# A change to a kernel

A Trainium2 kernel in Tile for eight cores. Each change is traced through the code before it is run; then its result is given, and at the end why.

## The reference

~~~python
import numpy as np
import jax
import jax.numpy as jnp
def _softmax(x, axis=-1):
    return jax.nn.softmax(x, axis=axis)
def _gelu(x):
    return jax.nn.gelu(x, approximate=True)
def _silu(x):
    return jax.nn.silu(x)
def _sigmoid(x):
    return jax.nn.sigmoid(x)
def _layernorm(x, axis=-1, eps=1e-05):
    m = jnp.mean(x, axis=axis, keepdims=True)
    v = jnp.var(x, axis=axis, keepdims=True)
    return (x - m) / jnp.sqrt(v + eps)
def _scatter_add(tgt, idx, src, axis=0):
    return tgt.at[idx].add(src)
def _segment_sum(src, seg, n):
    return jax.ops.segment_sum(src, seg, n)
kernel_name = 'mk_recurrent_d1_jaxref_r8_dbb3de'
def setup_float32(seed: int=0):
    np.random.seed(seed)
    _w = jnp.asarray
    def _L0_attn_setup():
        import jax, jax.numpy as jnp
        import numpy as np
        D_MODEL, NUM_HEADS, D_HEAD, SEQ, BATCH = (128, 16, 64, 512, 1)
        key = jax.random.key(0)
        ks = jax.random.split(key, 5)
        scale = 1.0 / np.sqrt(D_MODEL)
        x = jax.random.normal(ks[0], (BATCH, SEQ, D_MODEL), dtype=jnp.float32)
        W_K = jax.random.normal(ks[1], (NUM_HEADS, D_HEAD, D_MODEL), dtype=jnp.float32) * scale
        W_Q = jax.random.normal(ks[2], (NUM_HEADS, D_HEAD, D_MODEL), dtype=jnp.float32) * scale
        W_V = jax.random.normal(ks[3], (NUM_HEADS, D_HEAD, D_MODEL), dtype=jnp.float32) * scale
        W_O = jax.random.normal(ks[4], (D_MODEL, NUM_HEADS * D_HEAD), dtype=jnp.float32) * scale
        return {'x': x, 'W_K': W_K, 'W_Q': W_Q, 'W_V': W_V, 'W_O': W_O}
    _L0_attn_in = _L0_attn_setup()
    def _L0_ffn_setup():
        import jax, jax.numpy as jnp
        import numpy as np
        HIDDEN = 128
        INTER = 512
        key = jax.random.key(0)
        k1, k2, k3, k4, k5 = jax.random.split(key, 5)
        hidden_states = jax.random.normal(k1, (4, 256, HIDDEN), dtype=jnp.float32)
        W1 = jax.random.normal(k2, (HIDDEN, INTER), dtype=jnp.float32) * (1.0 / np.sqrt(HIDDEN))
        b1 = jax.random.normal(k3, (INTER,), dtype=jnp.float32) * 0.02
        W2 = jax.random.normal(k4, (INTER, HIDDEN), dtype=jnp.float32) * (1.0 / np.sqrt(INTER))
        b2 = jax.random.normal(k5, (HIDDEN,), dtype=jnp.float32) * 0.02
        return {'hidden_states': hidden_states, 'W1': W1, 'b1': b1, 'W2': W2, 'b2': b2}
    _L0_ffn_in = _L0_ffn_setup()
    _d = {'L0_attn_x': _L0_attn_in['x'], 'L0_attn_W_K': _L0_attn_in['W_K'], 'L0_attn_W_Q': _L0_attn_in['W_Q'], 'L0_attn_W_V': _L0_attn_in['W_V'], 'L0_attn_W_O': _L0_attn_in['W_O'], 'L0_ffn_W1': _L0_ffn_in['W1'], 'L0_ffn_b1': _L0_ffn_in['b1'], 'L0_ffn_W2': _L0_ffn_in['W2'], 'L0_ffn_b2': _L0_ffn_in['b2']}
    _x0 = _d['L0_attn_x']
    _d['L0_attn_x'] = jax.random.normal(jax.random.fold_in(jax.random.key(0), 1), (4, 1024, 128), dtype=_x0.dtype)
    del _x0
    return _d
def reference_float32(L0_attn_x, L0_attn_W_K, L0_attn_W_Q, L0_attn_W_V, L0_attn_W_O, L0_ffn_W1, L0_ffn_b1, L0_ffn_W2, L0_ffn_b2):
    def _L0_attn_ref(x, W_K, W_Q, W_V, W_O):
        import jax, jax.numpy as jnp
        import numpy as np
        D_MODEL, NUM_HEADS, D_HEAD, SEQ, BATCH = (128, 16, 64, 512, 1)
        B, S, D = x.shape
        d_head = W_K.shape[1]
        k = jnp.einsum('ihd,bpd->biph', W_K, x)
        q = jnp.einsum('ihd,bpd->biph', W_Q, x)
        v = jnp.einsum('ihd,bpd->biph', W_V, x)
        scores = jnp.einsum('biph,biqh->biqp', k, q)
        mask = jnp.tril(jnp.ones((S, S), dtype=x.dtype))
        scores_masked = jnp.tril(scores) - 10000000000.0 * (1.0 - mask)
        attn = jax.nn.softmax(scores_masked / np.sqrt(d_head), axis=-1)
        z = jnp.einsum('biph,biqp->biqh', v, attn)
        z_flat = jnp.transpose(z, (0, 2, 1, 3)).reshape(B, S, -1)
        out = jnp.einsum('df,bqf->bqd', W_O, z_flat)
        return out
    def _L0_ffn_ref(hidden_states, W1, b1, W2, b2):
        import jax, jax.numpy as jnp
        import numpy as np
        HIDDEN = 128
        INTER = 512
        h = jax.nn.relu(jnp.einsum('bsh,hi->bsi', hidden_states, W1) + b1)
        return jnp.einsum('bsi,ih->bsh', h, W2) + b2
    x = L0_attn_x
    xn = _layernorm(x, axis=-1)
    s = _L0_attn_ref(xn, L0_attn_W_K, L0_attn_W_Q, L0_attn_W_V, L0_attn_W_O)
    g = _silu(_L0_ffn_ref(xn, L0_ffn_W1, L0_ffn_b1, L0_ffn_W2, L0_ffn_b2))
    x = x + s * g
    return x
_drawn_inputs = setup_float32
def setup_float32(seed=0):
    import zlib
    import numpy as np
    out = dict(_drawn_inputs(seed))
    spreads = {}
    factors = {'L0_ffn_b1': 8.0, 'L0_ffn_b2': 8.0}
    for name, (base, spread) in spreads.items():
        noise = np.random.default_rng([zlib.crc32(name.encode()), seed]).standard_normal(out[name].shape)
        drawn = base * np.exp(spread * noise) if base else spread * noise
        out[name] = jnp.asarray(drawn.astype(out[name].dtype))
    for name, factor in factors.items():
        out[name] = (out[name] * factor).astype(out[name].dtype)
    return out
def setup_inputs():
    return {k: jnp.asarray(v).astype(jnp.bfloat16) for k, v in setup_float32(0).items()}
def reference(**inputs):
    out = reference_float32(**{k: v.astype(jnp.float32) for k, v in inputs.items()})
    return jax.tree.map(lambda v: v.astype(jnp.bfloat16), out)
~~~

## The kernel

This version passes the check below.

~~~python
import contextlib
import concourse.bass as bass
from concourse import mybir
from concourse.masks import make_identity
BF = mybir.dt.bfloat16
F32 = mybir.dt.float32
ACTF = mybir.ActivationFunctionType
ALU = mybir.AluOpType
ET = mybir.EngineType
def input_shard_spec():
    return {
        "L0_attn_x": (("core_a", "core_b"), None, None),
        "L0_attn_W_K": ("hbm", None, None),
        "L0_attn_W_Q": ("hbm", None, None),
        "L0_attn_W_V": ("hbm", None, None),
        "L0_attn_W_O": (None, "hbm"),
    }
def kernel(tc, ins, outs):
    nc = tc.nc
    x, out = ins["L0_attn_x"], outs[0]
    psum = bass.MemoryType.PSUM
    with (
        contextlib.ExitStack() as ctx,
        tc.tile_pool(name="const", bufs=1) as cp,
        tc.tile_pool(name="work", bufs=2) as wp,
        tc.tile_pool(name="pt", bufs=14) as ptp,
        tc.tile_pool(name="ps_s", bufs=2, space=psum) as ps_s,
        tc.tile_pool(name="ps_z", bufs=2, space=psum) as ps_z,
        tc.tile_pool(name="ps_m", bufs=2, space=psum) as ps_m,
        tc.manual_schedule(engines={ET.PE, ET.Activation, ET.DVE, ET.Pool}),
    ):
        every = [cp.tile([128, 8, 258 if jj == 3 else 256], BF, name=f"every{jj}") for jj in range(4)]
        minet = [cp.tile([128, 258 if jj == 3 else 256], BF, name=f"mine{jj}") for jj in range(4)]
        geve = cp.tile([128, 8, 512], BF, name="geve")
        pid = nc.gpsimd.partition_id()
        cc = ctx.enter_context(
            tc.collective(replica_groups=[list(range(8))], shared_outs=[e[:] for e in every] + [geve[:]], sems=5)
        )
        xs = cp.tile([128, 4, 2, 128], BF, name="xs")
        xv = x[0].rearrange("(j p t) d -> p j t d", p=128, t=2)
        wq = cp.tile([128, 4, 128], BF, name="wq")
        wk = cp.tile([128, 4, 128], BF, name="wk")
        wv = cp.tile([128, 4, 128], BF, name="wv")
        wo = cp.tile([128, 4, 128], BF, name="wo")
        w1 = cp.tile([128, 4, 128], BF, name="w1")
        w2 = cp.tile([128, 4, 128], BF, name="w2")
        b1 = cp.tile([128, 4], BF, name="b1")
        b2 = cp.tile([128, 128], BF, name="b2")
        def wview(name):
            return ins[name][:, :, :].rearrange("n h d -> (n h) d").rearrange("(c p) d -> p c d", p=128)
        wkv, wqv, wvv = wview("L0_attn_W_K"), wview("L0_attn_W_Q"), wview("L0_attn_W_V")
        nc.sync.dma_start(out=xs[:, 0], in_=xv[:, 0])
        nc.sync.dma_start(out=xs[:, 1], in_=xv[:, 1])
        nc.sync.dma_start(out=wk[:, 0], in_=wkv[:, 0])
        nc.sync.dma_start(out=wq[:, 0], in_=wqv[:, 0])
        nc.sync.dma_start(out=xs[:, 2], in_=xv[:, 2])
        nc.sync.dma_start(out=wv[:, 0], in_=wvv[:, 0])
        nc.sync.dma_start(out=xs[:, 3], in_=xv[:, 3])
        for w, v in ((wk, wkv), (wq, wqv), (wv, wvv)):
            nc.sync.dma_start(out=w[:, 1:4], in_=v[:, 1:4])
        nc.sync.dma_start(out=w1[:], in_=ins["L0_ffn_W1"][:, :].rearrange("h (c i) -> h c i", c=4))
        with nc.allow_non_contiguous_dma("small bias loads"):
            nc.sync.dma_start(out=b1[:], in_=ins["L0_ffn_b1"][:].rearrange("(c i) -> i c", c=4))
            nc.sync.dma_start(out=b2[:], in_=ins["L0_ffn_b2"][:].partition_broadcast(128))
        nc.sync.dma_start(out=w2[:], in_=ins["L0_ffn_W2"][:, :].rearrange("(c i) h -> i c h", c=4))
        nc.sync.dma_start(out=wo[:], in_=ins["L0_attn_W_O"][:, :].rearrange("d (c f) -> d c f", c=4))
        eps = cp.tile([128, 1], F32, name="eps")
        nc.vector.memset(eps[:], 1e-5)
        wz = cp.tile([128, 512], BF, name="wz")
        nc.vector.memset(wz[:], 0.0)
        ident = cp.tile([128, 128], BF, name="ident")
        make_identity(nc, ident[:])
        va = cp.tile([128, 8, 8, 65], BF, name="va")
        nc.gpsimd.memset(va[:, :, :, 64:65], 1.0)
        mv = cp.tile([128, 4, 2, 2], F32, name="mv")
        vpe = cp.tile([128, 4, 2], F32, name="vpe")
        cst = cp.tile([128, 3, 4, 2], F32, name="cst")
        nc.gpsimd.memset(cst[:, 0], 1e-5)
        nc.gpsimd.memset(cst[:, 1], -0.5)
        nc.gpsimd.memset(cst[:, 2], -1.0)
        rstd = cp.tile([128, 4, 2], F32, name="rstd")
        xn = cp.tile([128, 4, 2, 128], BF, name="xn")
        xh = cp.tile([128, 4, 2, 128], F32, name="xh")
        def ln_bn(j):
            sts = []
            for t in range(2):
                st = wp.tile([128, 6], F32, name="st", bufs=8)
                nc.vector.bn_stats(out=st[:], in_=xs[:, j, t])
                sts.append(st)
            return sts
        def ln_aggr(j, sts):
            for t in range(2):
                nc.vector.bn_aggr(out=mv[:, j, t], in_=sts[t][:])
        def ln_stat(j):
            ln_aggr(j, ln_bn(j))
        def ln_rstd(a, b):
            nc.gpsimd.tensor_tensor(out=vpe[:, a:b], in0=mv[:, a:b, :, 1], in1=cst[:, 0, a:b], op=ALU.add)
            nc.gpsimd.tensor_tensor(out=rstd[:, a:b], in0=vpe[:, a:b], in1=cst[:, 1, a:b], op=ALU.pow)
        def ln_sqrt(j):
            nc.scalar.activation(vpe[:, j : j + 1], mv[:, j : j + 1, :, 1], ACTF.Sqrt, bias=eps[:])
        def ln_recip(j):
            nc.vector.reciprocal(rstd[:, j : j + 1], vpe[:, j : j + 1])
        nb = cp.tile([128, 4, 2], F32, name="nb")
        def ln_norm_act(j):
            nc.gpsimd.tensor_tensor(out=nb[:, j], in0=mv[:, j, :, 0], in1=rstd[:, j], op=ALU.mult)
            nc.gpsimd.tensor_tensor(out=nb[:, j], in0=nb[:, j], in1=cst[:, 2, j], op=ALU.mult)
            for t in range(2):
                nc.scalar.activation(
                    xn[:, j, t], xs[:, j, t], ACTF.Identity, bias=nb[:, j, t : t + 1], scale=rstd[:, j, t : t + 1]
                )
        def ln_norm(j, eng):
            for t in range(2):
                eng.tensor_scalar(
                    out=xn[:, j, t], in0=xs[:, j, t], scalar1=mv[:, j, t, 0:1], scalar2=rstd[:, j, t : t + 1],
                    op0=ALU.subtract, op1=ALU.mult,
                )
        wkT = cp.tile([128, 4, 128], BF, name="wkT")
        wqT = cp.tile([128, 4, 128], BF, name="wqT")
        wvT = cp.tile([128, 4, 128], BF, name="wvT")
        woT = cp.tile([128, 4, 128], BF, name="woT")
        late = []
        def flush():
            while late:
                late.pop(0)()
        def evict(engine, dst, src):
            if engine == "act":
                nc.scalar.copy(dst, src)
            else:
                nc.vector.tensor_copy(dst, src)
                flush()
        gate = cp.tile([128, 4], F32, name="gate")
        def wktrans():
            p = ps_m.tile([128, 3, 128], BF, name="wktp", tag="m")
            for c in range(1, 4):
                nc.tensor.transpose(p[:, c - 1], wk[:, c], ident[:])
            nc.vector.tensor_tensor(
                out=wkT[:, 1:4], in0=p[:], in1=gate[:, 1:4].unsqueeze(2).to_broadcast([128, 3, 128]), op=ALU.mult
            )
        def wtrans(jobs):
            n = sum(b - a for _, _, a, b, _, _ in jobs)
            p = ps_m.tile([128, n, 128], BF, name="wtp", tag="m")
            o = 0
            for src, dst, a, b, scale, engine in jobs:
                for c in range(a, b):
                    nc.tensor.transpose(p[:, o + c - a], src[:, c], ident[:])
                o += b - a
            o = 0
            for src, dst, a, b, scale, engine in jobs:
                if engine == "act":
                    nc.scalar.activation(dst[:, a:b], p[:, o : o + b - a], ACTF.Copy, scale=scale)
                else:
                    nc.vector.tensor_scalar(
                        out=dst[:, a:b], in0=p[:, o : o + b - a], scalar1=scale, scalar2=None, op0=ALU.mult
                    )
                o += b - a
        xnT = cp.tile([128, 1024], BF, name="xnT")
        kq = cp.tile([128, 4, 2, 1024], BF, name="kq")
        def xtrans(jj):
            p = ps_m.tile([128, 2, 128], BF, name="xtp", tag="m")
            for t in range(2):
                nc.tensor.transpose(p[:, t], xn[:, jj, t], ident[:])
            nc.vector.tensor_copy(
                xnT[:, jj * 256 : jj * 256 + 256].rearrange("d (p t) -> d t p", t=2), p[:]
            )
        def kqp(c, jj, e1="dve", e2="dve"):
            p = ps_m.tile([128, 2, 256], F32, name="kqp", tag="m")
            cols = slice(jj * 256, jj * 256 + 256)
            for k, w in enumerate((wkT, wqT)):
                nc.tensor.matmul(p[:, k], w[:, c], xnT[:, cols], start=(k == 0), stop=(k == 1), skip_group_check=True)
            if c == 0:
                nc.vector.tensor_scalar(
                    out=kq[:, c, :, cols], in0=p[:], scalar1=gate[:, 0:1], scalar2=None, op0=ALU.mult
                )
                flush()
            elif e1 == e2:
                evict(e1, kq[:, c, :, cols], p[:])
            else:
                evict(e1, kq[:, c, 0, cols], p[:, 0])
                evict(e2, kq[:, c, 1, cols], p[:, 1])
        def v0(jj, engine):
            p = ps_m.tile([128, 2, 128], F32, name="v0p", tag="m")
            for t in range(2):
                kt = 2 * jj + t
                nc.tensor.matmul(
                    p[:, t], xnT[:, kt * 128 : kt * 128 + 128], wvT[:, 0],
                    start=(t == 0), stop=(t == 1), skip_group_check=True,
                )
            evict(engine, va[:, 2 * jj : 2 * jj + 2, 0:2, 0:64], p[:].rearrange("p t (h e) -> p t h e", h=2))
        def vproj(c, half, engine="dve"):
            p = ps_m.tile([128, 4, 128], F32, name="vp", tag="m")
            for i in range(4):
                kt = 4 * half + i
                nc.tensor.matmul(
                    p[:, i], xnT[:, kt * 128 : kt * 128 + 128], wvT[:, c],
                    start=(i == 0), stop=(i == 3), skip_group_check=True,
                )
            evict(
                engine, va[:, 4 * half : 4 * half + 4, 2 * c : 2 * c + 2, 0:64],
                p[:].rearrange("p k (h e) -> p k h e", h=2),
            )
        avg = cp.tile([128, 128], BF, name="avg")
        nc.gpsimd.memset(avg[:], 1.0 / 128.0)
        xnh = cp.tile([128, 512], BF, name="xnh")
        hT = cp.tile([128, 4, 512], BF, name="hT")
        gm = cp.tile([128, 512], BF, name="gm")
        g = cp.tile([128, 2, 512], BF, name="g")
        def ffn_x():
            nc.gpsimd.tensor_copy(out=xnh[:], in_=xnT[:, bass.ds((pid % 2) * 512, 512)])
        def ffn_h(k):
            p = ps_m.tile([128, 512], F32, name="hp", tag="m")
            nc.tensor.matmul(p[:], w1[:, k], xnh[:], start=True, stop=True)
            nc.vector.tensor_scalar(
                out=hT[:, k], in0=p[:], scalar1=b1[:, k : k + 1], scalar2=0.0, op0=ALU.add, op1=ALU.max
            )
            flush()
        def ffn_y(jl):
            p = ps_m.tile([128, 2, 128], F32, name="yp", tag="m")
            nc.tensor.matmul(
                p[:], avg[:], b2[:].unsqueeze(1).to_broadcast([128, 2, 128]), start=True, stop=False, skip_group_check=True
            )
            for t in range(2):
                for k in range(4):
                    hv = hT[:, k, jl * 256 : jl * 256 + 256].rearrange("i (p t) -> i t p", t=2)
                    nc.tensor.matmul(
                        p[:, t], hv[:, t], w2[:, k], start=False, stop=(t == 1 and k == 3), skip_group_check=True
                    )
            th = wp.tile([128, 2, 128], F32, name="th")
            nc.scalar.activation(th[:], p[:], ACTF.Tanh, scale=0.5)
            nc.vector.scalar_tensor_tensor(
                out=gm[:, jl * 256 : jl * 256 + 256].rearrange("p (t d) -> p t d", t=2), in0=th[:], scalar=1.0,
                in1=p[:], op0=ALU.add, op1=ALU.mult,
            )
            flush()
        def g_send():
            inc = cc.remote_dma_broadcast_einops(geve[:], gm[:], remote_sem=cc.sems[4], repeat="R p f -> S p R f")
            cc.wait_inc(cc.sems[4], inc, acquire=[geve[:]])
        def g_take():
            nc.gpsimd.tensor_copy(out=g[:], in_=geve[:, bass.ds((pid // 2) * 2, 2), :])
        units = []
        for c in range(3):
            for jj in range(4):
                units.append((jj, c, [2 * jj, 2 * jj + 1], True))
                for k in range(0, 2 * jj, 2):
                    units.append((jj, c, [k, k + 1], False))
        D = lambda jj: (jj, 3, [2 * jj, 2 * jj + 1], True)
        O = lambda jj, k: (jj, 3, [k, k + 1], False)
        units += [D(2), D(1), D(0), O(2, 0), O(2, 2), O(1, 0), D(3), O(3, 0), O(3, 2), O(3, 4)]
        n = len(units)
        avseq = []
        for c in range(4):
            for jj in range(4) if c < 3 else (0, 2, 1, 3):
                grp = [u for u in range(n) if units[u][0] == jj and units[u][1] == c]
                if c < 3:
                    grp = grp[1:] + grp[:1]
                elif jj == 3:
                    grp = grp[1:3] + grp[:1] + grp[3:]
                for i, u in enumerate(grp):
                    avseq.append((u, i == 0, i == len(grp) - 1))
        pts = {}
        one = cp.tile([128, 128], BF, name="one")
        nc.gpsimd.memset(one[:], 1.0)
        onef = cp.tile([128, 128], F32, name="onef")
        nc.gpsimd.memset(onef[:], 1.0)
        def scores(u):
            jj, c, kts, diag = units[u]
            p = ps_s.tile([128, 2, 512], F32, name="sp", tag="s")
            for i, kt in enumerate(kts):
                q0 = 128 if (diag and i == 1) else 0
                w = 256 - q0
                for hh in range(2):
                    rows = slice(hh * 64, hh * 64 + 64)
                    nc.tensor.matmul(
                        p[:, hh, i * 256 : i * 256 + w],
                        kq[rows, c, 0, kt * 128 : kt * 128 + 128],
                        kq[rows, c, 1, jj * 256 + q0 : jj * 256 + 256],
                        start=(i == 0), stop=(i == 1), skip_group_check=True,
                    )
            pt = ptp.tile([128, 2, 512], BF, name="pt")
            w = 384 if diag else 512
            nc.scalar.activation(pt[:, :, 0:w], p[:, :, 0:w], ACTF.Exp, scale=0.125)
            pts[u] = pt
            if u > 3:
                mask(u)
        def mask(u):
            pt = pts[u]
            if units[u][3]:
                v = pt[:].rearrange("p h (s q) -> p h s q", s=2)[:, :, :, 0:128]
                nc.gpsimd.affine_select(
                    out=v, in_=v, pattern=[[0, 2], [0, 2], [1, 128]], compare_op=ALU.is_ge, fill=0.0,
                    base=0, channel_multiplier=-1,
                )
        cur = {}
        rden = cp.tile([128, 4, 4, 2, 2], F32, name="rden")
        zsb = {}
        ztb = {}
        ok = cp.tile([128, 64], F32, name="ok")
        gok = cp.tile([128, 1], F32, name="gok")
        def certify():
            r = rden[:].rearrange("p c j t h -> p (c j t h)")
            nc.vector.tensor_scalar(out=ok[:], in0=r, scalar1=1e-30, scalar2=gok[:], op0=ALU.is_ge, op1=ALU.mult)
            nc.vector.scalar_tensor_tensor(out=ok[:], in0=r, scalar=1e30, in1=ok[:], op0=ALU.is_le, op1=ALU.mult)
            nc.vector.tensor_reduce(out=minet[3][:, 256:257], in_=ok[:], op=ALU.min, axis=mybir.AxisListType.X)
            nc.vector.tensor_copy(minet[3][:, 257:258], minet[3][:, 256:257])
        ga = cp.tile([128, 2, 4, 128], BF, name="ga")
        gq = cp.tile([128, 4], F32, name="gq")
        def gate_a(a, b):
            p = ps_s.tile([128, 2, 512], F32, name="gap", tag="s")
            for c in range(a, b):
                for hh in range(2):
                    rows = slice(hh * 64, hh * 64 + 64)
                    nc.tensor.matmul(
                        p[:, hh, (c - a) * 128 : (c - a) * 128 + 128], wq[rows, c], wk[rows, c],
                        start=(c == a), stop=(c == b - 1), skip_group_check=True,
                    )
            nc.scalar.copy(
                ga[:, :, a:b], p[:, :, 0 : (b - a) * 128].rearrange("p h (c e) -> p h c e", e=128)
            )
        def gate_b(c):
            p = ps_m.tile([128, 2, 128], F32, name="gbp", tag="m")
            for hh in range(2):
                nc.tensor.matmul(
                    p[:, hh], ga[:, hh, c], ga[:, hh, c], start=(hh == 0), stop=(hh == 1), skip_group_check=True
                )
            junk = wp.tile([128, 2, 128], F32, name="gjunk")
            nc.scalar.activation(junk[:], p[:], ACTF.Square, accum_out=gq[:, c : c + 1])
        def gate_c(a, b):
            p = ps_m.tile([128, 4], F32, name="gcp", tag="m")
            nc.tensor.matmul(p[:, a:b], onef[:], gq[:, a:b], start=True, stop=True)
            nc.vector.tensor_scalar(
                out=gate[:, a:b], in0=p[:, a:b], scalar1=400.0, scalar2=None, op0=ALU.is_le
            )
        def gate_all():
            nc.vector.tensor_reduce(out=gok[:], in_=gate[:], op=ALU.min, axis=mybir.AxisListType.X)
        def av(u, first, last):
            jj, c, kts, diag = units[u]
            if first:
                cur["z"] = ps_z.tile([128, 2, 2, 65], F32, name="zp", tag="z")
            z = cur["z"]
            pt = pts.pop(u)
            st = first
            for i, kt in enumerate(kts):
                for hh in range(2):
                    for t in range(2):
                        if diag and i == 1:
                            if t == 0:
                                continue
                            lhs = pt[:, hh, 256:384]
                        else:
                            lhs = pt[:, hh, i * 256 + t * 128 : i * 256 + t * 128 + 128]
                        nc.tensor.matmul(
                            z[:, t, hh], lhs, va[:, kt, 2 * c + hh], start=st, stop=last and i == 1,
                            skip_group_check=True,
                        )
                        st = False
            if last:
                if c not in zsb:
                    zsb[c] = wp.tile([128, 4, 2, 2, 64], BF, name="zs")
                r = rden[:, c, jj]
                nc.vector.reciprocal(r, z[:, :, :, 64])
                if c == 3 and jj == 3:
                    certify()
                late.append(
                    lambda: nc.vector.tensor_tensor(
                        out=zsb[c][:, jj], in0=z[:, :, :, 0:64],
                        in1=r.unsqueeze(3).to_broadcast([128, 2, 2, 64]), op=ALU.mult,
                    )
                )
        def ztrans(c, a, b):
            flush()
            if c not in ztb:
                ztb[c] = cp.tile([128, 4, 256], BF, name=f"zt{c}")
            p = ps_m.tile([128, b - a, 2, 128], BF, name="ztp", tag="m")
            for jj in range(a, b):
                for t in range(2):
                    nc.tensor.transpose(p[:, jj - a, t], zsb[c][:, jj, t].rearrange("p h e -> p (h e)"), ident[:])
            nc.vector.tensor_copy(ztb[c][:, a:b], p[:].rearrange("p j t q -> p j (t q)"))
        sems = list(cc.sems)
        ops = {}
        def outproj_a(jj):
            p = ps_m.tile([128, 2, 128], F32, name="op", tag="m")
            ops[jj] = p
            for c in range(3):
                for t in range(2):
                    zv = ztb[c][:, jj].rearrange("f (p t) -> f t p", t=2)
                    nc.tensor.matmul(
                        p[:, t], zv[:, t], woT[:, c], start=(c == 0 and t == 0), stop=False, skip_group_check=True
                    )
        def outproj_b(jj, send=True):
            p = ops.pop(jj)
            for t in range(2):
                zv = ztb[3][:, jj].rearrange("f (p t) -> f t p", t=2)
                nc.tensor.matmul(p[:, t], zv[:, t], woT[:, 3], start=False, stop=(t == 1), skip_group_check=True)
            sg = wp.tile([128, 2, 128], F32, name="sg")
            nc.vector.tensor_tensor(
                out=sg[:], in0=p[:],
                in1=g[:, jj // 2, (jj % 2) * 256 : (jj % 2) * 256 + 256].rearrange("p (t d) -> p t d", t=2), op=ALU.mult,
            )
            mine = minet[jj]
            nc.vector.tensor_tensor(
                out=mine[:, 0:256].rearrange("p (t d) -> p t d", t=2), in0=sg[:], in1=xh[:, jj], op=ALU.add
            )
            if not send:
                return
            inc = cc.remote_dma_broadcast_einops(every[jj][:], mine[:], remote_sem=sems[jj], repeat="R p f -> S p R f")
            cc.wait_inc(sems[jj], inc, acquire=[every[jj][:]])
        def finish(jj):
            ob = wp.tile([128, 4, 256], BF, name="ob", bufs=4)
            ev = every[jj][:, :, 0:256].rearrange("p (b h) f -> p b h f", h=2)
            ov = out[:, jj * 256 : jj * 256 + 256, :].rearrange("b (p t) d -> p b (t d)", t=2)
            for h in ((slice(0, 2), slice(2, 4)) if jj == 3 else (slice(0, 4),)):
                nc.vector.tensor_tensor(out=ob[:, h], in0=ev[:, h, 0], in1=ev[:, h, 1], op=ALU.add)
                nc.sync.dma_start(out=ov[:, h], in_=ob[:, h])
        warm = ps_z.tile([128, 512], F32, name="warm", tag="z")
        def dummy(k):
            for _ in range(k):
                nc.tensor.matmul(warm[:], wz[:, 0:128], wz[:], start=True, stop=True)
        dummy(7)
        ln_stat(0)
        ln_sqrt(0)
        st1 = ln_bn(1)
        ln_recip(0)
        ln_aggr(1, st1)
        ln_sqrt(1)
        ln_norm(0, nc.vector)
        ln_recip(1)
        gate_a(0, 1)
        wtrans([(wk, wkT, 0, 1, 1.0, "act"), (wq, wqT, 0, 1, 1.0, "act")])
        xtrans(0)
        gate_b(0)
        nc.scalar.preload_act_table_set("exp_and_others")
        ln_norm(1, nc.vector)
        dummy(1)
        gate_c(0, 1)
        kqp(0, 0)
        xtrans(1)
        wtrans([(wv, wvT, 0, 1, 1.0, "act")])
        st2 = ln_bn(2)
        scores(0)
        gate_a(1, 4)
        kqp(0, 1)
        ln_aggr(2, st2)
        ln_rstd(2, 3)
        ln_stat(3)
        v0(0, "dve")
        ln_norm(2, nc.vector)
        scores(1)
        ln_rstd(3, 4)
        scores(2)
        dummy(1)
        xtrans(2)
        ln_norm(3, nc.vector)
        kqp(0, 2)
        gate_b(1)
        gate_b(2)
        gate_b(3)
        wtrans([(wq, wqT, 1, 4, 1.0, "act")])
        xtrans(3)
        scores(3)
        gate_c(1, 4)
        wktrans()
        gate_all()
        v0(1, "dve")
        kqp(0, 3)
        scores(4)
        kqp(1, 0)
        for u in (0, 1, 2, 3):
            mask(u)
        ffn_x()
        nc.gpsimd.tensor_scalar(out=xh[:], in0=xs[:], scalar1=0.5, scalar2=0.0, op0=ALU.mult, op1=ALU.add)
        zq = []
        state = {"a": 0, "s": 5}
        F = [
            lambda: v0(2, "dve"), lambda: kqp(1, 1),
            lambda: wtrans([(wv, wvT, 1, 4, 1.0, "act"), (wo, woT, 0, 4, 0.5, "act")]),
            lambda: v0(3, "dve"), lambda: kqp(1, 2), lambda: vproj(1, 0),
            lambda: kqp(1, 3), lambda: vproj(1, 1),
            lambda: ffn_h(0), lambda: kqp(2, 0), lambda: ffn_h(1), lambda: kqp(2, 1), lambda: ffn_h(2),
            lambda: kqp(2, 2), lambda: ffn_h(3), lambda: kqp(2, 3), lambda: vproj(2, 0), lambda: vproj(2, 1),
            lambda: ffn_y(0), lambda: kqp(3, 0), lambda: ffn_y(1), lambda: kqp(3, 1), lambda: (kqp(3, 2), g_send()),
            lambda: kqp(3, 3), lambda: vproj(3, 0), lambda: (vproj(3, 1), g_take()),
        ]
        NF = [2, 3, 2, 2] + [2] * 9
        def pop():
            if F and state["f"] > 0:
                state["f"] -= 1
                F.pop(0)()
        while state["s"] < 31:
            lim = state["s"] - 2
            state["f"] = NF.pop(0) if NF else 0
            q, zq[:] = list(zq), []
            pop()
            k = 0
            while state["a"] < n and avseq[state["a"]][0] < lim and k < 2:
                u, first, last = avseq[state["a"]]
                av(u, first, last)
                state["a"] += 1
                k += 1
                if last:
                    zq.append(units[u][:2])
                if k == 1:
                    pop()
                    for jj, c in q:
                        if jj == 3:
                            ztrans(c, 0, 4)
                    q = []
            while F and state["f"] > 0:
                pop()
            flush()
            for _ in range(2):
                scores(state["s"])
                state["s"] += 1
        while F:
            pop() if state["f"] > 0 else F.pop(0)()
        todo = []
        fin = []
        def outb(jj):
            outproj_b(jj)
            fin.append(jj)
            if len(fin) > 2:
                finish(fin.pop(0))
        def step():
            if todo:
                todo.pop(0)()
        while state["a"] < n:
            s = state["s"]
            if s < n:
                scores(s)
                state["s"] += 1
            step()
            lim = s - 1 if s < n else n
            while state["a"] < n and avseq[state["a"]][0] < lim:
                u, first, last = avseq[state["a"]]
                av(u, first, last)
                state["a"] += 1
                if last:
                    flush()
                    jj, c = units[u][:2]
                    if c < 3:
                        if jj == 3:
                            todo.append(lambda c=c: ztrans(c, 0, 4))
                    else:
                        todo.append(lambda jj=jj: (ztrans(3, jj, jj + 1), outproj_a(jj)))
                        todo.append(lambda jj=jj: outb(jj))
            if len(todo) > 3:
                step()
        while todo:
            step()
        for jj in fin:
            finish(jj)
        fp = ps_m.tile([1, 8], F32, name="fp", tag="m")
        nc.tensor.matmul(fp[:], one[:, 0:1], every[3][:, :, 256], start=True, stop=True)
        fsum = cp.tile([1, 1], F32, name="fsum")
        nc.vector.tensor_reduce(out=fsum[:], in_=fp[:], op=ALU.add, axis=mybir.AxisListType.X)
        bad = cp.tile([1, 1], mybir.dt.int32, name="bad")
        nc.vector.tensor_scalar(out=bad[:], in0=fsum[:], scalar1=1023.5, scalar2=None, op0=ALU.is_lt)
        badv = nc.values_load(bad[0:1, 0:1], min_val=0, max_val=1)
        ctx.close()
        with tc.If(badv > 0):
            zf = cp.tile([128, 4, 8, 2, 64], BF, name="zf")
            tri = cp.tile([128, 1920], F32, name="tri")
            low = cp.tile([128, 1920], F32, name="low")
            nc.vector.memset(tri[:], 1.0)
            nc.gpsimd.affine_select(
                out=tri[:], in_=tri[:], pattern=[[-1, 1920]], compare_op=ALU.is_ge, fill=0.0, base=896,
                channel_multiplier=1,
            )
            nc.vector.tensor_scalar(out=low[:], in0=tri[:], scalar1=-1.0, scalar2=1e10, op0=ALU.add, op1=ALU.mult)
            kqh = cp.tile([64, 4, 2, 1024], BF, name="kqh")
            nc.sync.dma_start(out=kqh[:], in_=kq[64:128])
            with tc.For_i(0, 32) as it:
                c, qt = it // 8, it % 8
                for hh in range(2):
                    p = ps_s.tile([128, 1024], F32, name="fs", tag="s")
                    kv = (kqh[:] if hh else kq[0:64]).rearrange("r c k n -> r (c k n)")
                    for k0 in (0, 512):
                        nc.tensor.matmul(
                            p[:, k0 : k0 + 512], kv[:, bass.ds(c * 2048 + 1024 + qt * 128, 128)],
                            kv[:, bass.ds(c * 2048 + k0, 512)], start=True, stop=True,
                        )
                    sc = wp.tile([128, 1024], F32, name="fsc")
                    nc.vector.tensor_tensor(out=sc[:], in0=p[:], in1=tri[:, bass.ds(896 - qt * 128, 1024)], op=ALU.mult)
                    nc.vector.tensor_tensor(out=sc[:], in0=sc[:], in1=low[:, bass.ds(896 - qt * 128, 1024)], op=ALU.add)
                    mx = wp.tile([128, 1], F32, name="fmx")
                    nc.vector.tensor_reduce(out=mx[:], in_=sc[:], op=ALU.max, axis=mybir.AxisListType.X)
                    nc.vector.tensor_scalar(out=mx[:], in0=mx[:], scalar1=-0.125, scalar2=None, op0=ALU.mult)
                    pr = wp.tile([128, 1024], BF, name="fpr")
                    den = wp.tile([128, 1], F32, name="fden")
                    nc.scalar.activation(pr[:], sc[:], ACTF.Exp, bias=mx[:], scale=0.125, accum_out=den[:])
                    nc.vector.reciprocal(den[:], den[:])
                    tp = ps_m.tile([128, 8, 128], BF, name="ftp", tag="m")
                    for kt in range(8):
                        nc.tensor.transpose(tp[:, kt], pr[:, kt * 128 : kt * 128 + 128], ident[:])
                    pT = wp.tile([128, 8, 128], BF, name="fpT")
                    nc.vector.tensor_copy(pT[:], tp[:])
                    z = ps_z.tile([128, 64], F32, name="fz", tag="z")
                    for kt in range(8):
                        vv = va[:, kt].rearrange("p i e -> p (i e)")
                        nc.tensor.matmul(
                            z[:], pT[:, kt], vv[:, bass.ds((c * 2 + hh) * 65, 64)], start=(kt == 0), stop=(kt == 7)
                        )
                    zv = zf[:].rearrange("p c q h e -> p (c q h e)")
                    nc.vector.tensor_scalar(
                        out=zv[:, bass.ds(c * 1024 + qt * 128 + hh * 64, 64)], in0=z[:], scalar1=den[:], scalar2=None,
                        op0=ALU.mult,
                    )
            for c in range(4):
                zsb[c] = zf[:, c].rearrange("p (j t) h e -> p j t h e", t=2)
                ztrans(c, 0, 4)
            for jj in range(4):
                outproj_a(jj)
                outproj_b(jj, send=False)
            with tc.collective(replica_groups=[list(range(8))], shared_outs=[e[:] for e in every], sems=4) as c2:
                for jj in range(4):
                    inc = c2.remote_dma_broadcast_einops(
                        every[jj][:], minet[jj][:], remote_sem=c2.sems[jj], repeat="R p f -> S p R f"
                    )
                    c2.wait_inc(c2.sems[jj], inc, acquire=[every[jj][:]])
            for jj in range(4):
                finish(jj)
~~~

## The check

Each version is built for the chip and then run in the instruction-level simulator with its race detector on. The run must end, and the outputs must be finite and agree with the reference within bounds. A version can fail by a data race, a semaphore race, a deadlock, NaN or inf, wrong values, a read of memory that it has not written, or a refusal by the build. The simulator fills memory that was never written with NaN and refuses most reads of bytes that still belong to an earlier tile. Tile gives a tile its slot at its first write; tiles of one tag take their slots in the order in which the code first writes them, while other ready work may be reordered; a deadlock over slots is found when the kernel is built.

## Change 1, to the kernel above

~~~diff
--- before.py
+++ after.py
@@ -54,10 +54,11 @@
         nc.sync.dma_start(out=wk[:, 0], in_=wkv[:, 0])
         nc.sync.dma_start(out=wq[:, 0], in_=wqv[:, 0])
         nc.sync.dma_start(out=xs[:, 2], in_=xv[:, 2])
+        nc.sync.dma_start(out=wk[:, 1:4], in_=wkv[:, 1:4])
+        nc.sync.dma_start(out=wq[:, 1:4], in_=wqv[:, 1:4])
         nc.sync.dma_start(out=wv[:, 0], in_=wvv[:, 0])
         nc.sync.dma_start(out=xs[:, 3], in_=xv[:, 3])
-        for w, v in ((wk, wkv), (wq, wqv), (wv, wvv)):
-            nc.sync.dma_start(out=w[:, 1:4], in_=v[:, 1:4])
+        nc.sync.dma_start(out=wv[:, 1:4], in_=wvv[:, 1:4])
         nc.sync.dma_start(out=w1[:], in_=ins["L0_ffn_W1"][:, :].rearrange("h (c i) -> h c i", c=4))
         with nc.allow_non_contiguous_dma("small bias loads"):
             nc.sync.dma_start(out=b1[:], in_=ins["L0_ffn_b1"][:].rearrange("(c i) -> i c", c=4))
@@ -129,6 +130,8 @@
                 nc.vector.tensor_copy(dst, src)
                 flush()
         gate = cp.tile([128, 4], F32, name="gate")
+        def gate_w0():
+            nc.vector.tensor_scalar(out=wkT[:, 0], in0=wkT[:, 0], scalar1=gate[:, 0:1], scalar2=None, op0=ALU.mult)
         def wktrans():
             p = ps_m.tile([128, 3, 128], BF, name="wktp", tag="m")
             for c in range(1, 4):
@@ -167,7 +170,7 @@
             cols = slice(jj * 256, jj * 256 + 256)
             for k, w in enumerate((wkT, wqT)):
                 nc.tensor.matmul(p[:, k], w[:, c], xnT[:, cols], start=(k == 0), stop=(k == 1), skip_group_check=True)
-            if c == 0:
+            if c == 0 and jj == 0:
                 nc.vector.tensor_scalar(
                     out=kq[:, c, :, cols], in0=p[:], scalar1=gate[:, 0:1], scalar2=None, op0=ALU.mult
                 )
@@ -295,12 +298,19 @@
         ztb = {}
         ok = cp.tile([128, 64], F32, name="ok")
         gok = cp.tile([128, 1], F32, name="gok")
-        def certify():
+        okm = cp.tile([128, 1], F32, name="okm")
+        ok4 = cp.tile([128, 4], F32, name="ok4")
+        nc.gpsimd.memset(minet[3][:, 256:258], 0.0)
+        def check(o, r, seed, res):
+            nc.vector.tensor_scalar(out=o, in0=r, scalar1=1e-30, scalar2=seed, op0=ALU.is_ge, op1=ALU.mult)
+            nc.vector.scalar_tensor_tensor(out=o, in0=r, scalar=1e30, in1=o, op0=ALU.is_le, op1=ALU.mult)
+            nc.vector.tensor_reduce(out=res, in_=o, op=ALU.min, axis=mybir.AxisListType.X)
+        def certify_most():
             r = rden[:].rearrange("p c j t h -> p (c j t h)")
-            nc.vector.tensor_scalar(out=ok[:], in0=r, scalar1=1e-30, scalar2=gok[:], op0=ALU.is_ge, op1=ALU.mult)
-            nc.vector.scalar_tensor_tensor(out=ok[:], in0=r, scalar=1e30, in1=ok[:], op0=ALU.is_le, op1=ALU.mult)
-            nc.vector.tensor_reduce(out=minet[3][:, 256:257], in_=ok[:], op=ALU.min, axis=mybir.AxisListType.X)
-            nc.vector.tensor_copy(minet[3][:, 257:258], minet[3][:, 256:257])
+            check(ok[:, 0:60], r[:, 0:60], gok[:], okm[:])
+        def certify_last():
+            r = rden[:].rearrange("p c j t h -> p (c j t h)")
+            check(ok4[:], r[:, 60:64], okm[:], minet[3][:, 256:257])
         ga = cp.tile([128, 2, 4, 128], BF, name="ga")
         gq = cp.tile([128, 4], F32, name="gq")
         def gate_a(a, b):
@@ -315,19 +325,24 @@
             nc.scalar.copy(
                 ga[:, :, a:b], p[:, :, 0 : (b - a) * 128].rearrange("p h (c e) -> p h c e", e=128)
             )
-        def gate_b(c):
-            p = ps_m.tile([128, 2, 128], F32, name="gbp", tag="m")
-            for hh in range(2):
-                nc.tensor.matmul(
-                    p[:, hh], ga[:, hh, c], ga[:, hh, c], start=(hh == 0), stop=(hh == 1), skip_group_check=True
-                )
-            junk = wp.tile([128, 2, 128], F32, name="gjunk")
-            nc.scalar.activation(junk[:], p[:], ACTF.Square, accum_out=gq[:, c : c + 1])
+        def gate_b(a, b):
+            p = ps_s.tile([128, 2, 512], F32, name="gbp", tag="s")
+            for c in range(a, b):
+                for hh in range(2):
+                    nc.tensor.matmul(
+                        p[:, hh, (c - a) * 128 : (c - a) * 128 + 128], ga[:, hh, c], ga[:, hh, c],
+                        start=(c == a), stop=(c == b - 1), skip_group_check=True,
+                    )
+            for c in range(a, b):
+                junk = wp.tile([128, 2, 128], F32, name="gjunk")
+                nc.scalar.activation(
+                    junk[:], p[:, :, (c - a) * 128 : (c - a) * 128 + 128], ACTF.Square, accum_out=gq[:, c : c + 1]
+                )
         def gate_c(a, b):
             p = ps_m.tile([128, 4], F32, name="gcp", tag="m")
             nc.tensor.matmul(p[:, a:b], onef[:], gq[:, a:b], start=True, stop=True)
             nc.vector.tensor_scalar(
-                out=gate[:, a:b], in0=p[:, a:b], scalar1=400.0, scalar2=None, op0=ALU.is_le
+                out=gate[:, a:b], in0=p[:, a:b], scalar1=40.0, scalar2=None, op0=ALU.is_le
             )
         def gate_all():
             nc.vector.tensor_reduce(out=gok[:], in_=gate[:], op=ALU.min, axis=mybir.AxisListType.X)
@@ -357,14 +372,14 @@
                     zsb[c] = wp.tile([128, 4, 2, 2, 64], BF, name="zs")
                 r = rden[:, c, jj]
                 nc.vector.reciprocal(r, z[:, :, :, 64])
-                if c == 3 and jj == 3:
-                    certify()
                 late.append(
                     lambda: nc.vector.tensor_tensor(
                         out=zsb[c][:, jj], in0=z[:, :, :, 0:64],
                         in1=r.unsqueeze(3).to_broadcast([128, 2, 2, 64]), op=ALU.mult,
                     )
                 )
+                if c == 3 and jj == 3:
+                    late.append(certify_last)
         def ztrans(c, a, b):
             flush()
             if c not in ztb:
@@ -426,18 +441,21 @@
         gate_a(0, 1)
         wtrans([(wk, wkT, 0, 1, 1.0, "act"), (wq, wqT, 0, 1, 1.0, "act")])
         xtrans(0)
-        gate_b(0)
+        gate_b(0, 1)
         nc.scalar.preload_act_table_set("exp_and_others")
         ln_norm(1, nc.vector)
         dummy(1)
         gate_c(0, 1)
         kqp(0, 0)
         xtrans(1)
-        wtrans([(wv, wvT, 0, 1, 1.0, "act")])
+        dummy(1)
+        scores(0)
         st2 = ln_bn(2)
-        scores(0)
+        gate_w0()
         gate_a(1, 4)
         kqp(0, 1)
+        dummy(1)
+        wtrans([(wv, wvT, 0, 1, 1.0, "act")])
         ln_aggr(2, st2)
         ln_rstd(2, 3)
         ln_stat(3)
@@ -445,18 +463,16 @@
         ln_norm(2, nc.vector)
         scores(1)
         ln_rstd(3, 4)
+        gate_b(1, 4)
         scores(2)
-        dummy(1)
+        dummy(2)
         xtrans(2)
         ln_norm(3, nc.vector)
         kqp(0, 2)
-        gate_b(1)
-        gate_b(2)
-        gate_b(3)
+        gate_c(1, 4)
         wtrans([(wq, wqT, 1, 4, 1.0, "act")])
         xtrans(3)
         scores(3)
-        gate_c(1, 4)
         wktrans()
         gate_all()
         v0(1, "dve")
@@ -516,7 +532,9 @@
         def outb(jj):
             outproj_b(jj)
             fin.append(jj)
-            if len(fin) > 2:
+            if jj == 1:
+                certify_most()
+            elif len(fin) > 3:
                 finish(fin.pop(0))
         def step():
             if todo:
@@ -565,6 +583,14 @@
                 channel_multiplier=1,
             )
             nc.vector.tensor_scalar(out=low[:], in0=tri[:], scalar1=-1.0, scalar2=1e10, op0=ALU.add, op1=ALU.mult)
+            for c in range(4):
+                tp = ps_m.tile([128, 128], BF, name="fwk", tag="m")
+                nc.tensor.transpose(tp[:], wk[:, c], ident[:])
+                nc.vector.tensor_copy(wkT[:, c], tp[:])
+                p = ps_s.tile([128, 1024], F32, name="fk", tag="s")
+                for k0 in (0, 512):
+                    nc.tensor.matmul(p[:, k0 : k0 + 512], wkT[:, c], xnT[:, k0 : k0 + 512], start=True, stop=True)
+                nc.vector.tensor_copy(kq[:, c, 0], p[:])
             kqh = cp.tile([64, 4, 2, 1024], BF, name="kqh")
             nc.sync.dma_start(out=kqh[:], in_=kq[64:128])
             with tc.For_i(0, 32) as it:
~~~

### Trace

1. Hunks in the diff's order.
 - Loads: `wk[:, 1:4]` and `wq[:, 1:4]` move up on the SP queue; `wv[:, 1:4]` follows.
 - New `gate_w0` multiplies `wkT[:, 0]` in place by `gate[:, 0:1]` on VectorE.
 - `kqp`: the gated eviction now runs only for `c == 0 and jj == 0`.
 - `certify` splits into `certify_most` (`ok`, `okm`, 60 columns) and `certify_last` (`ok4`, 4 columns, `minet[3][:, 256:257]`). A Pool memset covers `minet[3][:, 256:258]`.
 - `gate_b(a, b)` moves from tag "m" to tag "s", several chunks per tile.
 - `gate_c` bound goes from 400.0 to 40.0.
 - `av` queues `certify_last` in `late`.
 - Prologue reorder, with extra `dummy` calls.
 - `outb`: `certify_most()` at `jj == 1`, and `finish` only past three entries.
 - Fallback: `wkT` is rebuilt and `kq[:, c, 0]` recomputed, through tags "m" and "s".

2. Loads. The same regions are written once each. `gate_a(1, 4)` reads `wq`, `wk` chunks 1 to 3 under those names. Tile adds the waits. Closed.

3. `gate_w0`. Its neighbours: `kqp(0, 0)` reads the ungated `wkT[:, 0]`, and `kqp(0, 1)` reads the gated one. The write follows the first read (WAR) and precedes the second (RAW), both tracked by Tile. `gate[:, 0:1]` is written by `gate_c(0, 1)` before `kqp(0, 0)`. The operands are bf16 SBUF and an fp32 [128,1] scalar, legal on VectorE. With gate = 1 nothing changes; with gate = 0, K is zero for jj = 1..3 and Q is kept. For jj = 0 the eviction covers `p[:]`, so both K and Q are multiplied. This asymmetry matters only if the gate can be 0; kept for step 8.

4. New `gate_b`. `p[:, hh]` is 512 fp32, one bank. For a = 1, b = 4, each bank gets three matmuls at columns 0, 128 and 256, with `start` only at c = 1. The Trainium skill's PSUM page says such a start clears the whole bank's bits, and later disjoint columns without it overwrite. So the three products stay apart. Square reads the same columns into `gq[:, c : c + 1]`. Tag "s" order is gate_a, gate_b, scores(0), gate_a, scores(1), gate_b, scores(2). Each tile's ScalarE reader precedes in program order the write two tiles later, so no cycle arises. Closed.

5. Is `okm` written before `certify_last` reads it? Units: 30 for c < 3; then 30 D2, 31 D1, 32 D0, 33 and 34 O2, 35 O1, 36 D3, 37 to 39 O3. The c = 3 part of `avseq` is 32, 30, 33, 34, 31, 35, 37, 38, 36, 39. The main loop runs 13 trips with two av each, leaving a = 26 and s = 31.
 - s=31: av 27, 28, 29, 26; todo gets ztrans(2).
 - s=32: that step runs. s=33: nothing.
 - s=34, lim 33: av 32, 30; todo z0, o0.
 - s=35: z0; av 33. s=36: o0; av 34, 31; todo z2, o2.
 - s=37: z2; av 35; todo o2, z1, o1 (three, so no extra step).
 - s=38: o2; lim 37 stops unit 37.
 - s=39: z1; av 37.
 - s=40: `step()` runs o1, hence `certify_most()`, and only then av 38, 36, 39 with the flush that runs `certify_last`.
 So `okm` comes first, by one position in the last trip.

6. Contents of the checks. At `certify_most`, `rden` columns 0 to 59 are c = 0..2 whole and c = 3 with jj 0, 2, 1, all written. Columns 60 to 63 come from the reciprocal of the last av, ahead of the flush. `minet[3][:, 257]` now comes from the Pool memset, so the 258-column send has no unwritten byte. `outproj_b(3)` sends after `certify_last`. `gok` from `gate_all` precedes them. `fin` reaches 4 at jj = 3: finish(0), then 2, 1, 3; `ob` has 4 slots. Closed.

7. What is compared with 40? `gate_a` forms M = Wq_hᵀ Wk_h (128 x 128) per head, `gate_b` forms MᵀM, and the accumulated squares summed by `onef` give the sum over two heads of ||MᵀM||². The weights are normals scaled by 1/sqrt(128), and `spreads` is empty, so W_K and W_Q are unchanged. Each entry of M sums 64 products of variance 1/128², so ||M||² is about 128·128·64/128² = 64. M has rank at most 64, so ||MᵀM||² is at least 64²/64 = 64 per head, 128 for the pair. With the spread of the singular values the estimate is near 2·64 = 128 per head, 256 per chunk. That agrees with the old bound of 400 being met. Against 40.0, `is_le` gives 0 for every chunk on every core.

8. Consequence of gate = 0. `gok` is 0, so `ok`, `okm`, `ok4` and `minet[3][:, 256]` are 0. The fast path stays finite, since zero scores give exp = 1. `fsum` is 0 on every core, below 1023.5, so `badv` is 1 and all eight cores enter the `tc.If` body. Its result is the final output. Does that body restore everything that was gated?
 - K: `wkT[:, c]` is retransposed from `wk`, and `kq[:, c, 0]` is rewritten for all 1024 columns. Right. The tiles "fwk" and "fk" fit one and two banks, and VectorE evicts them.
 - Q: only `kq[:, c, 0]` is rewritten; index 1 is untouched. For c ≥ 1 and for c = 0, jj = 1..3, Q was evicted ungated. For c = 0, jj = 0, `out=kq[:, c, :, cols], in0=p[:], scalar1=gate[:, 0:1]` wrote Q as zero in columns 0 to 255.
 - No later printed line writes `kq[:, 0, 1, 0:256]`.

9. The fallback loop. Trip it = 0 (c = 0, qt = 0): the stationary operand is `kv[:, bass.ds(1024, 128)]`, Q of tokens 0 to 127, all zero for both heads (`kqh` copies the same zeros). Then `sc` is 0 where allowed and -1e10 elsewhere, so `pr` is 1 over the allowed keys: a uniform causal average. Trip 1 (qt = 1) is the same. Trip 2 reads columns 256 on, which are good. Trip 8 (c = 1) and trip 31 read good Q. So two heads per core, four of sixteen per batch over the pair, are wrong for tokens 1 to 255.

10. Is the difference large? True logits q·k/8 have spread about 1, so real weights are far from uniform. The error in z per feature is about sqrt(1.7/t) at token t; over 256 wrong features times W_O it is about 1.4 times that. Times g near 0.35 to 0.4, that is about 0.2 at t near 10 and 0.06 at t near 100, on outputs of order 1. Finite, and well above bf16 rounding.

11. Other places in the body. `tri` at offset 896 - qt·128 gives p + qt·128 - k ≥ 0, the right mask. `zf`, `ztrans`, `outproj` and the second collective use data written there or earlier. The body's entry into a second collective while a peer may still read `every` rests on the collective's own handshake, whose inside is not printed.

12. Weighing. The gate falls to 0 on every schedule, the fallback always decides the output, and its Q for c = 0, tokens 0 to 255, stays zero. That is certain and finite. A fault of the second collective is only possible. The forecast is wrong values.

Verdict before the run: it gives wrong values (chance of passing: 5 in 100).

### Result

The version gave wrong values.

~~~text
AssertionError: relative error 5.332942e-02 > 2e-2
assert 0.053329422965172554 < 0.02
~~~

## Trying a fix

Steps 7 to 9 found this fault: `0.053329422965172554 < 0.02` is the finite error of zero Q in `kq[:, 0, 1, 0:256]`, read by the fallback that the 40.0 bound selects. The repair tried here restores that Q; keeping 40.0 leaves the gate as strict.

~~~diff
--- before.py
+++ after.py
@@ -592,4 +592,7 @@
                     nc.tensor.matmul(p[:, k0 : k0 + 512], wkT[:, c], xnT[:, k0 : k0 + 512], start=True, stop=True)
                 nc.vector.tensor_copy(kq[:, c, 0], p[:])
+            p = ps_s.tile([128, 1024], F32, name="fq", tag="s")
+            nc.tensor.matmul(p[:, 0:256], wqT[:, 0], xnT[:, 0:256], start=True, stop=True)
+            nc.vector.tensor_copy(kq[:, 0, 1, 0:256], p[:, 0:256])
             kqh = cp.tile([64, 4, 2, 1024], BF, name="kqh")
             nc.sync.dma_start(out=kqh[:], in_=kq[64:128])
~~~

`wqT[:, 0]` and `xnT` are never gated, so the new product restores Q before the `kqh` copy and the loop read it. The other Q regions were already good. The `fq` tile fits the two banks of a tag "s" slot and has one reader. The remaining risk is a second numerical error in the fallback, which now supplies every output; its mask, layout and softmax agree with the reference on paper. Chance of passing: 88 in 100.

The patched version passed the check.

The run confirms that rebuilding Q for chunk 0, columns 0 to 255, is enough with the bound still at 40.0; the patched version was not run on a chip. The patch cures the fault and adds one matmul and one copy in the fallback, with no part of the change given up. By the arithmetic of step 7 these inputs still take the fallback, so the run does not show the fast path's values being accepted.

## Why change 1 failed

A fallback must rebuild every operand that it reads and that the guard may have scaled, from sources the guard left alone. The rule comes from the code: `kqp(0, 0)` scales both halves of `kq[:, 0, :, 0:256]`, while `wqT[:, 0]` and `xnT` stay unscaled. Before the change the fallback rebuilt neither K nor Q; only gates of 1 under the bound of 400.0 protected it. A chip would give wrong values too: the arithmetic is in the code, and no timing enters.

The trace in hindsight. Steps 7 to 9 decided it. A recount of the 128 floor, the 256 estimate, the `avseq` order in step 5 and the 60 + 4 split of `rden` agrees, and step 10's size fits the error. The doubt of step 11, a second collective while a peer may still read `every`, rests on unprinted internals. By step 7's arithmetic both the failing run and the patched version enter that body, and neither reported a race there; that does not settle the chip.

To carry over. When a guard's bound changes, compute the guarded quantity for the test's inputs; if the fallback becomes live, check that it rebuilds every buffer that it reads and that the guard scaled, here Q as well as K.
